# Row normalisation before the feed-forward stage moved from the Vector engine to GpSimd

A Trainium2 kernel in raw Bass, reviewed for correctness before it was run.

## The reference

~~~python
import numpy as np
import jax
import jax.numpy as jnp
def _softmax(x, axis=-1):
    return jax.nn.softmax(x, axis=axis)
def _gelu(x):
    return jax.nn.gelu(x, approximate=True)
def _silu(x):
    return jax.nn.silu(x)
def _sigmoid(x):
    return jax.nn.sigmoid(x)
def _layernorm(x, axis=-1, eps=1e-05):
    m = jnp.mean(x, axis=axis, keepdims=True)
    v = jnp.var(x, axis=axis, keepdims=True)
    return (x - m) / jnp.sqrt(v + eps)
def _scatter_add(tgt, idx, src, axis=0):
    return tgt.at[idx].add(src)
def _segment_sum(src, seg, n):
    return jax.ops.segment_sum(src, seg, n)
kernel_name = 'mk_flamingo_gated_d1_seqx_r4_1da69b'
def setup_inputs(seed: int=0):
    np.random.seed(seed)
    _w = jnp.asarray
    def _rec_inputs():
        import jax
        import jax.numpy as jnp
        _rk = jax.random.key(seed)
        x = -7.109e-05 + 0.9999 * jax.random.normal(jax.random.fold_in(_rk, 1), (4, 512, 512), jnp.float32)
        _lenS = 512 - jax.random.randint(jax.random.fold_in(_rk, 7), (4,), 0, max(1, 512 // 4) + 1, jnp.int32)
        _lenS2 = 512 - jax.random.randint(jax.random.fold_in(_rk, 8), (4,), 0, max(1, 512 // 4) + 1, jnp.int32)
        _ctx_512P = jax.random.normal(jax.random.fold_in(_rk, 11), (4, 16, 128), jnp.float32)
        _ctx_512c = jax.random.dirichlet(jax.random.fold_in(_rk, 511), 0.3 * jnp.ones((16,), jnp.float32), (4, 512))
        _ctx_512t = jnp.einsum('bsk,bkd->bsd', _ctx_512c, _ctx_512P)
        _ctx_512t = _ctx_512t * jax.lax.rsqrt(jnp.mean(jnp.square(_ctx_512t)) + 1e-12) * 0.953939
        ctx_512 = 2.81802e-05 + 1.00001 * (_ctx_512t + 0.3 * jax.random.normal(jax.random.fold_in(_rk, 611), (4, 512, 128), jnp.float32))
        _g = jax.random.normal(jax.random.fold_in(_rk, 9001), (2, 1), jnp.float32)
        _g = jnp.sign(_g) * jnp.maximum(jnp.abs(_g), 1.0) + (_g == 0) * 1.0
        g_xattn = _g[0]
        g_ffn = _g[1]
        return (x, ctx_512, g_xattn, g_ffn)
    x, ctx_512, g_xattn, g_ffn = _rec_inputs()
    def _L0_xattn_setup():
        import jax, jax.numpy as jnp
        import numpy as np
        EPS = 1e-06
        IMAGE_DIMS = 512
        key = jax.random.key(seed)
        k1, k2, k3 = jax.random.split(key, 3)
        B, I, J, D = (16, 512, 512, 128)
        p = jax.random.normal(k1, (B, I, J), dtype=jnp.float32)
        k_v = jax.random.normal(k2, (B, J, D), dtype=jnp.float32)
        W_k = jax.random.normal(k3, (D, D), dtype=jnp.float32) * (1.0 / np.sqrt(D))
        b_k = jnp.zeros((D,), dtype=jnp.float32)
        ln_gamma = jnp.ones((J,), dtype=jnp.float32)
        ln_beta = jnp.zeros((J,), dtype=jnp.float32)
        return {'p': p, 'k_v': k_v, 'W_k': W_k, 'b_k': b_k, 'ln_gamma': ln_gamma, 'ln_beta': ln_beta}
    _L0_xattn_all = _L0_xattn_setup()
    _L0_xattn_in = {k: v for k, v in _L0_xattn_all.items() if k in ('W_k', 'b_k', 'ln_gamma', 'ln_beta')}
    del _L0_xattn_all
    def _L0_ffn_setup():
        import jax, jax.numpy as jnp
        import numpy as np
        TOP_K = 2
        CAPACITY_FACTOR = 1.0
        def _ffn(x, w1, w2):
            h = x @ w1
            x1, x2 = jnp.split(h, 2, axis=-1)
            return x1 * jax.nn.silu(x2) @ w2
        key = jax.random.key(seed)
        ks = jax.random.split(key, 6)
        B, S, D, F, E_r, E_s = (4, 512, 512, 256, 7, 1)
        sc_in = 1.0 / np.sqrt(D)
        sc_mid = 1.0 / np.sqrt(F)
        return {'x': jax.random.normal(ks[0], (B, S, D), dtype=jnp.float32), 'gate_w': jax.random.normal(ks[1], (D, E_r), dtype=jnp.float32) * sc_in, 'expert_bias': jnp.zeros((E_r,), dtype=jnp.float32), 'shared_w1': jax.random.normal(ks[2], (E_s, D, 2 * F), dtype=jnp.float32) * sc_in, 'shared_w2': jax.random.normal(ks[3], (E_s, F, D), dtype=jnp.float32) * sc_mid, 'routed_w1': jax.random.normal(ks[4], (E_r, D, 2 * F), dtype=jnp.float32) * sc_in, 'routed_w2': jax.random.normal(ks[5], (E_r, F, D), dtype=jnp.float32) * sc_mid}
    _L0_ffn_all = _L0_ffn_setup()
    _L0_ffn_in = {k: v for k, v in _L0_ffn_all.items() if k in ('gate_w', 'expert_bias', 'shared_w1', 'shared_w2', 'routed_w1', 'routed_w2')}
    del _L0_ffn_all
    return {'x': x, 'ctx_512': ctx_512, 'g_xattn': g_xattn, 'g_ffn': g_ffn, 'L0_xattn_W_k': _L0_xattn_in['W_k'], 'L0_xattn_b_k': _L0_xattn_in['b_k'], 'L0_xattn_ln_gamma': _L0_xattn_in['ln_gamma'], 'L0_xattn_ln_beta': _L0_xattn_in['ln_beta'], 'L0_ffn_gate_w': _L0_ffn_in['gate_w'], 'L0_ffn_expert_bias': _L0_ffn_in['expert_bias'], 'L0_ffn_shared_w1': _L0_ffn_in['shared_w1'], 'L0_ffn_shared_w2': _L0_ffn_in['shared_w2'], 'L0_ffn_routed_w1': _L0_ffn_in['routed_w1'], 'L0_ffn_routed_w2': _L0_ffn_in['routed_w2']}
def reference(x, ctx_512, g_xattn, g_ffn, L0_xattn_W_k, L0_xattn_b_k, L0_xattn_ln_gamma, L0_xattn_ln_beta, L0_ffn_gate_w, L0_ffn_expert_bias, L0_ffn_shared_w1, L0_ffn_shared_w2, L0_ffn_routed_w1, L0_ffn_routed_w2):
    import jax
    import jax.numpy as jnp
    def _L0_xattn_ref(p, k_v, W_k, b_k, ln_gamma, ln_beta):
        import jax, jax.numpy as jnp
        import numpy as np
        EPS = 1e-06
        IMAGE_DIMS = 512
        kv = k_v @ W_k.T + b_k
        out = jnp.einsum('bij,bjd->bid', p, kv)
        scale = IMAGE_DIMS ** (-0.5)
        sim = jnp.einsum('bid,bjd->bij', out, kv) * scale
        mu = jnp.mean(sim, axis=-1, keepdims=True)
        var = jnp.var(sim, axis=-1, keepdims=True)
        sim = (sim - mu) * jax.lax.rsqrt(var + EPS) * ln_gamma + ln_beta
        attn = jax.nn.softmax(sim, axis=-1)
        return attn
    def _L0_ffn_ref(x, gate_w, expert_bias, shared_w1, shared_w2, routed_w1, routed_w2):
        import jax, jax.numpy as jnp
        import numpy as np
        TOP_K = 2
        CAPACITY_FACTOR = 1.0
        def _ffn(x, w1, w2):
            h = x @ w1
            x1, x2 = jnp.split(h, 2, axis=-1)
            return x1 * jax.nn.silu(x2) @ w2
        B, S, D = x.shape
        E_r = gate_w.shape[1]
        T = B * S
        capacity = max(1, int(CAPACITY_FACTOR * T / E_r))
        flat_x = x.reshape(T, D)
        shared_sum = jax.vmap(_ffn, in_axes=(None, 0, 0))(flat_x, shared_w1, shared_w2).sum(0)
        gate_logits = flat_x @ gate_w + expert_bias
        aff = jax.nn.sigmoid(gate_logits)
        _, topk_idx = jax.lax.top_k(aff, TOP_K)
        mask = (topk_idx[:, :, None] == jnp.arange(E_r)[None, None, :]).any(axis=1)
        score = jnp.where(mask, aff, -1.0).T
        _, sel_idx = jax.lax.top_k(score, capacity)
        kept = jnp.take_along_axis(mask.T, sel_idx, axis=1)
        w = jnp.where(kept, jnp.take_along_axis(aff.T, sel_idx, axis=1), 0.0)
        inp = flat_x[sel_idx]
        out = jax.vmap(_ffn)(inp, routed_w1, routed_w2)
        routed_sum = jnp.zeros_like(flat_x).at[sel_idx].add(out * w[:, :, None])
        return (shared_sum + routed_sum).reshape(B, S, D)
    x = x + jnp.tanh(g_xattn[0]) * _L0_xattn_ref(_layernorm(x, axis=-1), ctx_512, L0_xattn_W_k, L0_xattn_b_k, L0_xattn_ln_gamma, L0_xattn_ln_beta)
    x = x + jnp.tanh(g_ffn[0]) * _L0_ffn_ref(_layernorm(x, axis=-1), L0_ffn_gate_w, L0_ffn_expert_bias, L0_ffn_shared_w1, L0_ffn_shared_w2, L0_ffn_routed_w1, L0_ffn_routed_w2)
    return x
_drawn_inputs = setup_inputs
def setup_inputs(seed=0):
    import zlib
    import numpy as np
    out = dict(_drawn_inputs(seed))
    spreads = {'L0_xattn_b_k': (0.0, 2.0),
     'L0_xattn_ln_gamma': (1.0, 0.6),
     'L0_xattn_ln_beta': (0.0, 2.0),
     'L0_ffn_expert_bias': (0.0, 0.1)}
    factors = {'L0_xattn_W_k': 4.323}
    for name, (base, spread) in spreads.items():
        noise = np.random.default_rng([zlib.crc32(name.encode()), seed]).standard_normal(out[name].shape)
        drawn = base * np.exp(spread * noise) if base else spread * noise
        out[name] = jnp.asarray(drawn.astype(out[name].dtype))
    for name, factor in factors.items():
        out[name] = (out[name] * factor).astype(out[name].dtype)
    return out
~~~

## The kernel before

This version passed the check below.

Parts that the change does not touch are left out, as marked.

~~~python
from contextlib import ExitStack
import numpy as np
import concourse.bass as bass
from concourse import mybir
F32 = mybir.dt.float32
F32R = mybir.dt.float32r
BF16 = mybir.dt.bfloat16
I32 = mybir.dt.int32
U32 = mybir.dt.uint32
U8 = mybir.dt.uint8
ALU = mybir.AluOpType
ACT = mybir.ActivationFunctionType
AX = mybir.AxisListType
P = 128
NB = 4
S = 512
D = 512
C = 128
T = NB * S
TT = S // P
NT = T // P
KD = D // P
F = 256
E = 7
CAP = T // E
GE = -(-CAP // P)
GSZ = [min(P, CAP - g * P) for g in range(GE)]
SIM_SCALE2 = 512.0
EPS_SIM = 1e-6
EPS_LN = 1e-5
LEVELS = 4
NIBBLE = 16
CAND = NIBBLE - 1
ROUNDS = 2 * LEVELS
W1N, W2N = KD, 2
NV = 5
def build(nc, x, ctx_in, g_x, g_f, W_k, b_k, gamma, beta, gate_w, ebias, sw1, sw2, rw1, rw2, out):
    with ExitStack() as stack:
        def alloc(where, name, shape, dt=F32):
            return where.enter_context(nc.sbuf_tensor(name, shape, dt))
# ... lines 41 to 44 left out
        def sem(name):
            return stack.enter_context(nc.semaphore(name))
        bank = [stack.enter_context(nc.psum_tensor(f"bank{i}", [P, 512], F32)) for i in range(8)]
        h_dram = nc.dram_tensor("h_rows", [T, D], F32, kind="Internal").ap()
# ... lines 49 to 121 left out
        bnh = sb("bnh", [P, TT, 6])
        mvh = sb("mvh", [P, NT, 2])
        vh = sb("vh", [P, NT])
        rh = sb("rh", [P, NT])
        with ExitStack() as gathered_space:
            hgT = [pair(gathered_space, f"hgT{i}", [P, KD, CAP]) for i in range(2)]
            xg = [alloc(gathered_space, f"xg{i}", [P, GE - 1, D]) for i in range(2)]
            xg_tail = [alloc(gathered_space, f"xg_tail{i}", [P, D]) for i in range(2)]
        hT = [pair(stack, f"hT{i}", [P, KD, S]) for i in range(2)]
        with ExitStack() as attention:
            h = alloc(attention, "h", [P, TT, D])
            gw_raw = alloc(attention, "gw_raw", [P, KD, P])
            gw = alloc(attention, "gw", [P, KD, P], F32R)
            zT = alloc(attention, "zT", [P, S])
            prob = alloc(attention, "prob", [P, TT, S])
# ... lines 137 to 145 left out
            Wk_rows = alloc(attention, "Wk_rows", [P, C])
        w1r = [pair(stack, "w1r0", [P, KD, 2 * F]), w1s]
        w2r = [pair(stack, "w2r0", [P, 2, D]), w2s]
        w1_raw.append(sb("w1_raw1", [P, KD, 2 * F]))
        w2_raw.append(sb("w2_raw1", [P, 2, D]))
        with ExitStack() as choice:
            hot = alloc(choice, "hot", [P, 2, NB, P, TT], BF16)
            place = alloc(choice, "place", [P, NB, 2 * NV, GE, E * TT], BF16)
            hit = alloc(choice, "hit", [P, NB, E, CAND, TT], BF16)
            rowc = alloc(choice, "rowc", [P, 2, E, NT])
            ing = alloc(choice, "ing", [P, GE, E * NT], BF16)
            told = alloc(choice, "told", [P, 2 * NV, E * NT], BF16)
        with ExitStack() as late:
            yr = [alloc(late, f"yr{i}", [P, GE, D]) for i in range(2)]
        block = stack.enter_context(nc.Block())
        ld_wk, ld_bk, ld_gates, ld_gb, ld_eb, ld_gw = (sem(n) for n in
            ("ld_wk", "ld_bk", "ld_gates", "ld_gb", "ld_eb", "ld_gw"))
        ld_ctx = [sem(f"ld_ctx{i}") for i in range(NB)]
        ld_x = [sem(f"ld_x{i}") for i in range(NB)]
        ld_w1 = [sem(f"ld_w1_{i}") for i in range(2)]
        ld_w2 = [sem(f"ld_w2_{i}") for i in range(2)]
        xg_clear = sem("xg_clear")
        st_h = sem("st_h")
        st_x = [sem(f"st_x{i}") for i in range(NB)]
        st_y = [sem(f"st_y{i}") for i in range(2)]
        gath = [[sem(f"gath{i}_{g}") for g in range(GE)] for i in range(2)]
        scat = [sem(f"scat{i}") for i in range(2)]
        y_landed = sem("y_landed")
        c_pool, c_iota, c_wk, c_wkT, c_tanh, c_gw = (sem(n) for n in
            ("c_pool", "c_iota", "c_wk", "c_wkT", "c_tanh", "c_gw"))
        w1_hi, w1_lo, w2_hi, w2_lo = (sem(n) for n in ("w1_hi", "w1_lo", "w2_hi", "w2_lo"))
        p_ctxT, p_xT, p_kvT, p_kvc, p_outT, p_S = (sem(n) for n in
            ("p_ctxT", "p_xT", "p_kvT", "p_kvc", "p_outT", "p_S"))
        e_ctxT, e_xT, e_kvT, e_kvcT, e_kvc, e_outT = (sem(n) for n in
            ("e_ctxT", "e_xT", "e_kvT", "e_kvcT", "e_kvc", "e_outT"))
        e_ssq, e_vs, e_rs, e_scaled, e_logit, e_exp, e_vh, e_rh, e_h = (sem(n) for n in
            ("e_ssq", "e_vs", "e_rs", "e_scaled", "e_logit", "e_exp", "e_vh", "e_rh", "e_h"))
        p_hT, p_zT, p_z, p_x2, p_x1, p_y = (sem(n) for n in ("p_hT", "p_zT", "p_z", "p_x2", "p_x1", "p_y"))
        e_hi, e_hT, e_zT, e_z, e_th, e_u, e_g, e_ghi, e_glo, e_y = (sem(n) for n in
            ("e_hi", "e_hT", "e_zT", "e_z", "e_th", "e_u", "e_g", "e_ghi", "e_glo", "e_y"))
        r_sig, r_one, r_told, r_hit, r_cnt, r_flags, r_flagsP, r_hot, r_slot, r_idx, r_weight = (sem(n) for n in
            ("r_sig", "r_one", "r_told", "r_hit", "r_cnt", "r_flags", "r_flagsP", "r_hot", "r_slot", "r_idx", "r_weight"))
        q_hgT, q_x2, q_x1, q_y = (sem(n) for n in ("q_hgT", "q_x2", "q_x1", "q_y"))
        f_hi, f_hgT, f_th, f_u, f_g, f_ghi, f_glo, f_y = (sem(n) for n in
            ("f_hi", "f_hgT", "f_th", "f_u", "f_g", "f_ghi", "f_glo", "f_y"))
        def bc(ap, shape):
            return ap.broadcast_to(shape)
        counts = bank[7][:, 0:E * CAND]
        zps = bank[7][:, :].rearrange("p (t e) -> p t e", e=P)
        LO = 32
        total_ps = bank[7][:, 0:2 * E * NT]
        prefix_ps = bank[7][:, 2 * E * NT:4 * E * NT]
        slots_ps = bank[5][:, 0:NV * GE * E]
        FRONT = (4, 5, 6, 7, 4, 5, 6, 7)
        CTX, X0, KEYS, X1, X2, KVC, X3, ATTEND = range(8)
        X_AT = (X0, X1, X2, X3)
        ROWS_BANK = ((4, 5, 6, 4), (6, 4, 5, 6), (5, 6, 4, 5), (0, 1, 2, 3))
        UP_BANK = (((5, 6), (4, 5)), ((4, 5), (6, 4)), ((6, 4), (5, 6)), ((4, 5), (6, 4)))
        def front_bank(i):
            return bank[FRONT[i]]
        def rows_T(f):
            return hT[f % 2]
        def rows_T_bank(f, k):
            return bank[ROWS_BANK[f][k]]
        def hidden_bank(f, half, part):
            return bank[UP_BANK[f][half][part]]
        def tile_of(t):
            return xs[:, t, :]
        def of(b):
            return slice(b * TT, (b + 1) * TT)
        RING = (4, 5, 6, 7, 2, 3)
        PIECES = 4 + GE
# ... lines 218 to 229 left out
        def _(sp):
# ... lines 231 to 235 left out
            def load_x(b):
                sp.dma_start(xs[:, of(b), :], x_rows[b]).then_inc(ld_x[b], 16)
            def load_raw(i, w1, w2):
                sp.dma_start(w1_raw[i][:, :, :], w1.rearrange("(k p) f -> p k f", p=P)).then_inc(ld_w1[i], 16)
# ... lines 240 to 242 left out
            def store_rows(b):
                sp.wait_ge(e_h, b + 1)
                sp.dma_start(h_rows[b], h[:, :, :]).then_inc(st_h, 16)
                sp.dma_start(out_rows[b], xs[:, of(b), :]).then_inc(st_x[b], 16)
            load_ctx(0)
            sp.dma_start(Wk_rows[:, :], W_k).then_inc(ld_wk, 16)
# ... lines 249 to 262 left out
            store_rows(2)
            sp.wait_ge(e_logit, NT)
            load_weights(1)
            store_rows(3)
# ... lines 267 to 271 left out
        def _(pe):
            def transpose(out_ap, in_ap, n=P):
                return nc.tensor.transpose(out_ap, in_ap, ident[0:n, 0:n])
            def product(out_ap, pieces, first=True, final=True):
# ... lines 276 to 278 left out
                return last
            def both(p, *at):
                return p[0][at], p[1][at]
            A = slice(None)
# ... lines 283 to 315 left out
            def scores(b):
                pe.wait_ge(e_outT, b + 1)
                if b > 0:
                    pe.wait_ge(e_scaled, TT * b)
                for t in range(TT):
                    nc.tensor.matmul(bank[t][:, :], outT[:, t * P:(t + 1) * P], kvcT[:, :], start=True, stop=True).then_inc(p_S, 1)
            def rows_back(f, k):
                pe.wait_ge(e_h, f + 1)
                for t in range(TT):
                    last = transpose(rows_T_bank(f, k)[:, t * P:(t + 1) * P], h[:, t, k * P:(k + 1) * P])
                last.then_inc(p_hT, 1)
            def gate(f):
                for k in range(KD):
                    pe.wait_ge(e_hT, KD * f + k + 1)
                    for part in range(2):
                        last = nc.tensor.matmul(bank[7][:, :], gw[:, k, :], rows_T(f)[part][:, k, :],
# ... lines 332 to 338 left out
            def up(f, half, part):
                col = slice((1 - part) * F + half * P, (1 - part) * F + half * P + P)
                product(hidden_bank(f, half, part)[:, :], [(both(w1s, A, k, col), both(rows_T(f), A, k, A))
                                                           for k in range(KD)]).then_inc((p_x2, p_x1)[part], 1)
            def down(f, t):
                col = slice(t * P, (t + 1) * P)
# ... lines 345 to 425 left out
            pe.wait_ge(w2_lo, W2N)
            pe.wait_ge(e_scaled, NT - 3)
            down(0, 0)
            logits(2)
            for t in range(1, TT):
                pe.wait_ge(e_scaled, NT - 3 + t)
                down(0, t)
            up(2, 0, 0)
# ... lines 434 to 442 left out
            def count(r):
                for q in range(NB):
                    pe.wait_ge(r_hit, NB * r + q + 1)
                    for t in range(TT):
                        last = nc.tensor.matmul(counts, ones[:, :], hit[:, q, :, :, t],
# ... lines 448 to 498 left out
            def gathered(e, pieces):
                for k in pieces:
                    for g in range(GE):
                        if k == 0:
                            pe.wait_ge(gath[e % 2][g], 16 * (e // 2 + 1))
                        if k == 0 and g == 0:
                            pe.wait_ge(f_hgT, KD * e - 1)
                        if k > 1 and g == 0:
                            pe.wait_ge(f_hgT, KD * e + k - 1)
                        last = rows_cols(e, g, k, P)
                    last.then_inc(q_hgT, 1)
            def routed_up(e, half, part):
# ... lines 511 to 520 left out
                product(up_bank(e, half, part)[:, 0:CAP], [(both(w, A, k, col), both(hgT[e % 2], A, k, A))
                                                           for k in range(KD)]).then_inc((q_x2, q_x1)[part], 1)
            def routed_down(e, g, half):
                if half == 0:
# ... lines 525 to 533 left out
                if half == 1:
                    last.then_inc(q_y, 1)
            pe.wait_ge(e_y, TT * NB)
            gathered_first()
            for e in range(E):
                pe.wait_ge(f_hgT, KD * e + KD)
                pe.wait_ge(w1_lo, W1N * (e + 2))
                routed_up(e, 0, 0)
# ... lines 542 to 558 left out
        def _(act):
# ... lines 560 to 568 left out
            for at in (0, LO):
                act.dma_start(gw_raw[:, :, at:at + E], gate_w.rearrange("(k p) e -> p k e", p=P)).then_inc(ld_gw, 16)
            def copy(dst, src):
                return nc.scalar.activation(dst, src, ACT.Copy)
# ... lines 573 to 608 left out
            def squares(b):
                for t in range(TT):
                    act.wait_ge(p_S, TT * b + t + 1)
                    nc.scalar.activation(ys[t // 2][:, t % 2, :], bank[t][:, :], ACT.Square,
                                         accum_out=ssq[:, b * TT + t:b * TT + t + 1]).then_inc(e_ssq, 1)
            def exps(b, tiles):
                for t in tiles:
                    act.wait_ge(e_logit, TT * b + t + 1)
                    nc.scalar.activation(prob[:, t, :], prob[:, t, :], ACT.Exp, bias=nmax[:, t:t + 1], scale=-1.0,
                                         accum_out=esum[:, t:t + 1]).then_inc(e_exp, 1)
            def rows_upper(f):
                for k in range(KD):
                    act.wait_ge(p_hT, KD * f + k + 1)
                    copy(rows_T(f)[0][:, k, :], rows_T_bank(f, k)[:, :]).then_inc(e_hi, 1)
            def gate_logits(f):
# ... lines 624 to 710 left out
            gate_logits(3)
            act.wait_ge(e_z, NB)
            nc.scalar.activation(wt[:, :, :].rearrange("p e t -> p (e t)"), z[:, :, :].rearrange("p e t -> p (e t)"),
                                 ACT.Tanh, scale=0.5).then_inc(r_sig, 1)
            for t in range(TT):
                shared_rows(1, t)
            act.wait_ge(st_h, 16 * NB)
            upper_expert_w1(0, (0, 1))
            gate_tanh(2, 1)
# ... lines 720 to 729 left out
            def gathered_upper(e, k):
                act.wait_ge(q_hgT, KD * e + k + 1)
                copy(hgT[e % 2][0][:, k, :], rows_bank(e, k)[:, 0:CAP]).then_inc(f_hi, 1)
            def routed_tanh(e, half):
# ... lines 734 to 746 left out
            act.wait_ge(r_weight, 1)
            for k in range(KD):
                gathered_upper(0, k)
            for e in range(E):
# ... lines 751 to 774 left out
        def _(pool):
            g_ = nc.gpsimd
            g_.memset(gw_raw[:, :, :], 0.0).then_inc(c_gw, 1)
            g_.memset(ident[:, :], 0.0)
            g_.memset(ones[:, :], 1.0).then_inc(c_pool, 1)
            g_.memset(minus[:, :], -1.0)
            g_.memset(mhalf[:, :], -0.5).then_inc(c_pool, 1)
            g_.drain()
            g_.affine_select(out=ident[:, :], in_=ident[:, :], compare_op=ALU.not_equal, fill=1.0, base=0,
                             pattern=[[-1, P]], channel_multiplier=1).then_inc(c_pool, 1)
            g_.affine_select(out=later[:, :], in_=minus[:, :], compare_op=ALU.is_ge, fill=0.0, base=0,
                             pattern=[[-1, P]], channel_multiplier=1).then_inc(c_pool, 1)
            g_.iota(prefi[:, :, 0], [[-1, E]], base=E, channel_multiplier=0).then_inc(c_iota, 1)
            g_.iota(row_i[:, :], [[0, 1]], base=0, channel_multiplier=1).then_inc(c_iota, 1)
            g_.iota(tile_i[:, :], [[1, NT]], base=0, channel_multiplier=0).then_inc(c_iota, 1)
            for step, dst in ((NIBBLE, high), (1, low)):
                g_.iota(dst[:, :, :], [[step, CAND], [0, TT]], base=step, channel_multiplier=0,
                        allow_small_or_imprecise_dtypes=True).then_inc(c_iota, 1)
            g_.iota(group[:, :, :], [[1, GE], [0, E * NT]], base=0, channel_multiplier=0,
                    allow_small_or_imprecise_dtypes=True).then_inc(c_iota, 1)
            g_.iota(iota_s[:, :, :], [[1, P], [0, TT]], base=1, channel_multiplier=0,
                    allow_small_or_imprecise_dtypes=True).then_inc(c_iota, 1)
            def inverse_root_scores(b):
                pool.wait_ge(e_vs, b + 1)
                g_.tensor_tensor(rs[:, of(b)], vs[:, of(b)], mhalf[:, :], ALU.pow).then_inc(e_rs, 1)
            def inverse_root_rows(b):
                pool.wait_ge(e_vh, b + 1)
                g_.tensor_tensor(rh[:, of(b)], vh[:, of(b)], mhalf[:, :], ALU.pow).then_inc(e_rh, 1)
            def lower_w1(n, w, pieces):
                for k in pieces:
                    pool.wait_ge(w1_hi, W1N * n + k + 1)
                    g_.tensor_tensor(w[1][:, k, :], w1_raw[0][:, k, :], w[0][:, k, :].bitcast(F32), ALU.subtract).then_inc(w1_lo, 1)
            def lower_w2(n, w, pieces):
                for k in pieces:
                    pool.wait_ge(w2_hi, W2N * n + k + 1)
                    g_.tensor_tensor(w[1][:, k, :], w2_raw[0][:, k, :], w[0][:, k, :].bitcast(F32), ALU.subtract).then_inc(w2_lo, 1)
            def add_to_out(f, half):
                i = 2 * f + half
                if half == 0:
                    pool.wait_ge(st_x[f], 16)
                pool.wait_ge(e_y, 2 * i + 2)
                g_.dma_start(out_rows[f, :, 2 * half:2 * half + 2, :], ys[i % 2][:, :, :], accum_op=ALU.add).then_inc(st_y[i % 2], 16)
            lower_w1(0, w1s, (0, 1))
            inverse_root_scores(0)
            lower_w1(0, w1s, (2, 3))
            lower_w2(0, w2s, (0, 1))
            for b in range(NB - 1):
                inverse_root_rows(b)
                inverse_root_scores(b + 1)
            inverse_root_rows(NB - 1)
            add_to_out(0, 0)
            add_to_out(0, 1)
            pool.wait_ge(r_one, 1)
            def tell(n, ap):
                told_n = told[:, :, :].rearrange("p (c n) (e t) -> p n c e t", n=NV, t=NT)[:, n, :, :, :]
                return g_.tensor_tensor(told_n, one[:, :, :, :], ap, ALU.mult)
            tell(0, bc(tile_f[:, :].unsqueeze(1).unsqueeze(1), [P, 2, E, NT]))
            tell(1, bc(row_f[:, :].unsqueeze(1).unsqueeze(1), [P, 2, E, NT]))
            pool.wait_ge(r_sig, 1)
            g_.tensor_scalar(wt[:, :, :], wt[:, :, :], 0.5, 0.5, ALU.mult, ALU.add)
            g_.drain()
            g_.tensor_scalar(wt[:, :, :], wt[:, :, :], gt[:, 1:2], None, ALU.mult)
            g_.drain()
            for i in range(3):
                g_.tensor_copy(wpart[:, :, :], wt[:, :, :])
                g_.drain()
                last = tell(2 + i, bc(wpart[:, :, :].unsqueeze(1), [P, 2, E, NT]))
                g_.tensor_tensor(wt[:, :, :], wt[:, :, :], wpart[:, :, :], ALU.subtract)
                g_.drain()
            last.then_inc(r_told, 1)
            add_to_out(1, 0)
            add_to_out(1, 1)
            lower_w1(1, w1r[0], range(W1N))
            lower_w2(1, w2r[0], range(W2N))
            pool.wait_ge(p_x1, 2 * NB)
            for i in range(2):
                g_.memset(xg_tail[i][:, :], 0.0).then_inc(xg_clear, 1)
            add_to_out(2, 0)
            add_to_out(2, 1)
            pool.wait_ge(st_h, 16 * NB)
            pool.wait_ge(xg_clear, 2)
            pool.wait_ge(r_idx, 1)
            def index(e, g):
                return bass.IndirectOffsetOnAxis(ap=tok[0:GSZ[g], g * E + e:g * E + e + 1].bitcast(U32), axis=0)
# ... lines 859 to 868 left out
            for i in range(2):
                pool.wait_ge(st_y[i], 16 * NB)
            for e in range(E):
                if e + 2 < E:
                    pool.wait_ge(q_hgT, KD * e + KD)
                    gather(e + 2)
                if e >= 1:
                    pool.wait_ge(scat[(e - 1) % 2], 16 * GE * ((e - 1) // 2 + 1))
                    g_.sem_inc(y_landed, 1)
                for g in range(GE):
                    pool.wait_ge(f_y, GE * e + g + 1)
                    g_.indirect_dma_start(rows, index(e, g), yr[e % 2][0:GSZ[g], g, :], None, bounds_check=T - 1,
                                          compute_op=ALU.add).then_inc(scat[e % 2], 16)
            for i in range(2):
                pool.wait_ge(scat[i], 16 * GE * len(range(i, E, 2)))
        @block.vector
        def _(dve):
            v = nc.vector
            def settle():
                return v.drain()
            def x_stats(b):
                dve.wait_ge(ld_x[b], 16)
                for t in range(TT):
                    v.bn_stats(bnx[:, t, :], tile_of(b * TT + t))
                settle()
                for t in range(TT):
                    v.bn_aggr(mvx[:, t, :], bnx[:, t, :])
                settle()
                v.tensor_scalar(vq[:, of(b)], mvx[:, :, 1], EPS_LN, EPS_SIM * SIM_SCALE2, ALU.add, ALU.mult)
                settle()
            def centre_keys(b):
                dve.wait_ge(e_kvT, b + 1)
                v.tensor_scalar(kvsum[:, :], kvsum[:, :], 1.0 / S, None, ALU.mult)
                settle()
                v.tensor_scalar(kvcT[:, :], kvT[:, :], kvsum[:, 0:1], None, ALU.subtract).then_inc(e_kvcT, 1)
            def score_variance(b):
                dve.wait_ge(e_ssq, TT * b + TT)
                v.scalar_tensor_tensor(vs[:, of(b)], ssq[:, of(b)], 1.0 / S, vq[:, of(b)], ALU.mult, ALU.add).then_inc(e_vs, 1)
            def scale_scores(b):
                dve.wait_ge(e_rs, b + 1)
                for t in range(TT):
                    at = b * TT + t
                    v.scalar_tensor_tensor(prob[:, t, :], bank[t][:, :], rs[:, at:at + 1], gamma_b[:, :],
                                           ALU.mult, ALU.mult).then_inc(e_scaled, 1)
            def negative_logits():
                settle()
                for t in range(TT):
                    v.tensor_tensor_reduce(out=prob[:, t, :], in0=prob[:, t, :], in1=beta_b[:, :], scale=-1.0,
                                           scalar=3.0e38, op0=ALU.add, op1=ALU.min,
                                           accum_out=nmax[:, t:t + 1]).then_inc(e_logit, 1)
            def add_attention(b):
                dve.wait_ge(e_exp, TT * b + TT)
                v.reciprocal(coef[:, :], esum[:, :])
                settle()
                v.tensor_scalar(coef[:, :], coef[:, :], gt[:, 0:1], None, ALU.mult)
                settle()
                for t in range(TT):
                    v.scalar_tensor_tensor(tile_of(b * TT + t), prob[:, t, :], coef[:, t:t + 1], tile_of(b * TT + t),
                                           ALU.mult, ALU.add)
                settle()
            def row_stats(b):
                for t in range(TT):
                    v.bn_stats(bnh[:, t, :], tile_of(b * TT + t))
                settle()
                for t in range(TT):
                    v.bn_aggr(mvh[:, b * TT + t, :], bnh[:, t, :])
                settle()
                v.tensor_scalar(vh[:, of(b)], mvh[:, of(b), 1], EPS_LN, None, ALU.add).then_inc(e_vh, 1)
            def normalise(b):
                dve.wait_ge(e_rh, b + 1)
                if b > 0:
                    dve.wait_ge(p_hT, KD * b)
                    dve.wait_ge(st_h, 16 * b)
                for t in range(TT):
                    at = b * TT + t
                    last = v.tensor_scalar(h[:, t, :], tile_of(at), mvh[:, at, 0:1], rh[:, at:at + 1], ALU.subtract, ALU.mult)
                last.then_inc(e_h, 1)
            def rows_lower(f):
                for k in range(KD):
                    dve.wait_ge(e_hi, KD * f + k + 1)
                    v.tensor_tensor(rows_T(f)[1][:, k, :], rows_T_bank(f, k)[:, :], rows_T(f)[0][:, k, :].bitcast(F32),
                                    ALU.subtract).then_inc(e_hT, 1)
            def take_logits(f):
                dve.wait_ge(p_z, f + 1)
                v.tensor_tensor(zsum[:, :, :], zps[:, :, 0:E], bc(eb[:, :].unsqueeze(1), [P, TT, E]), ALU.add)
                settle()
                v.tensor_tensor(z[:, :, of(f)].rearrange("p e t -> p t e"), zps[:, :, LO:LO + E], zsum[:, :, :], ALU.add).then_inc(e_z, 1)
            def gate_first(f, half):
                dve.wait_ge(e_th, 2 * f + half + 1)
                v.scalar_tensor_tensor(th[:, half, :], th[:, half, :], 1.0, hidden_bank(f, half, 0)[:, :], ALU.add, ALU.mult).then_inc(e_u, 1)
            def gate_second(f, half):
                dve.wait_ge(p_x1, 2 * f + half + 1)
                v.scalar_tensor_tensor(gf[:, half, :], th[:, half, :], 0.5, hidden_bank(f, half, 1)[:, :], ALU.mult, ALU.mult).then_inc(e_g, 1)
            def gate_lower(f, half):
                dve.wait_ge(e_ghi, 2 * f + half + 1)
                v.tensor_tensor(gT[f % 2][1][:, half, :], gf[:, half, :], gT[f % 2][0][:, half, :].bitcast(F32), ALU.subtract).then_inc(e_glo, 1)
            centre_keys(0)
            x_stats(0)
            x_stats(1)
            dve.wait_ge(c_iota, 7)
            v.tensor_copy(pref[:, :, :], prefi[:, :, :])
            v.tensor_copy(row_f[:, :], row_i[:, :])
            v.tensor_copy(tile_f[:, :], tile_i[:, :])
            v.memset(nofirst[:, :, :, :], 1.0)
            settle()
            v.memset(nofirst[:, :, :, 0:1], 0.0)
            score_variance(0)
            x_stats(2)
            centre_keys(1)
            dve.wait_ge(ld_gb, 32)
            scale_scores(0)
            negative_logits()
            x_stats(3)
            dve.wait_ge(c_gw, 2)
            v.tensor_tensor(gw[:, :, LO:LO + E], gw_raw[:, :, LO:LO + E], gw[:, :, 0:E].bitcast(F32), ALU.subtract).then_inc(c_gw, 1)
            dve.wait_ge(c_tanh, 1)
            add_attention(0)
            row_stats(0)
            score_variance(1)
            scale_scores(1)
            centre_keys(2)
            normalise(0)
            negative_logits()
            rows_lower(0)
            dve.wait_ge(ld_eb, 16)
            take_logits(0)
            add_attention(1)
            row_stats(1)
            gate_first(0, 0)
            settle()
            gate_second(0, 0)
            score_variance(2)
            scale_scores(2)
            centre_keys(3)
            normalise(1)
            negative_logits()
            gate_lower(0, 0)
            gate_first(0, 1)
            settle()
            gate_second(0, 1)
            rows_lower(1)
            gate_lower(0, 1)
            take_logits(1)
            add_attention(2)
            row_stats(2)
            gate_first(1, 0)
            settle()
            gate_second(1, 0)
            score_variance(3)
            scale_scores(3)
            normalise(2)
            negative_logits()
            gate_lower(1, 0)
            gate_first(1, 1)
            settle()
            gate_second(1, 1)
            rows_lower(2)
            gate_lower(1, 1)
            take_logits(2)
            add_attention(3)
            row_stats(3)
            gate_first(2, 0)
            normalise(3)
            rows_lower(3)
            gate_second(2, 0)
            gate_lower(2, 0)
            take_logits(3)
            settle()
            v.tensor_scalar(signs[:, :, :], z[:, :, :].bitcast(I32), 31, -2 ** 31, ALU.arith_shift_right, ALU.bitwise_or)
            settle()
            v.tensor_tensor(ordered[:, :, :], z[:, :, :].bitcast(I32), signs[:, :, :], ALU.bitwise_xor)
            def per_token(ap):
                return bc(ap.unsqueeze(1), [P, E, NT])
            def choose(src, dst):
                v.tensor_reduce(m1[:, :], src[:, :, :].rearrange("p e t -> p t e"), AX.X, ALU.max)
                settle()
                v.tensor_tensor(eq[:, :, :], src[:, :, :], per_token(m1[:, :]), ALU.is_equal)
                settle()
                v.tensor_tensor(key[:, :, :], eq[:, :, :], bc(pref[:, :, :], [P, E, NT]), ALU.mult)
                settle()
                v.tensor_reduce(m1[:, :], key[:, :, :].rearrange("p e t -> p t e"), AX.X, ALU.max)
                settle()
                v.tensor_tensor(dst, key[:, :, :], per_token(m1[:, :]), ALU.is_equal)
                settle()
            choose(z, one[:, 0, :, :])
            v.scalar_tensor_tensor(z2[:, :, :], one[:, 0, :, :], -3.0e38, z[:, :, :], ALU.mult, ALU.add)
            settle()
            choose(z2, one[:, 1, :, :])
            v.tensor_tensor(mask[:, :, :], one[:, 0, :, :], one[:, 1, :, :], ALU.add).then_inc(r_one, 1)
            settle()
            v.tensor_tensor(plane[:, :, :, :].rearrange("p l e t -> p l (e t)"),
                            ordered[:, :, :].bitcast(U8).rearrange("p e (t l) -> p l (e t)", l=LEVELS),
                            bc(mask[:, :, :].rearrange("p e t -> p (e t)").unsqueeze(1), [P, LEVELS, E * NT]), ALU.mult)
            settle()
            def per_expert(ap):
                return bc(ap.unsqueeze(2), [P, E, NT])
            def find_digit(r, scores, thresholds, step):
                for q in range(NB):
                    ts = slice(q * TT, (q + 1) * TT)
                    v.tensor_tensor(hit[:, q, :, :, :], bc(scores[:, :, ts].unsqueeze(2), [P, E, CAND, TT]),
# ... lines 1069 to 1083 left out
                if r == 7:
                    gate_lower(3, 1)
                dve.wait_ge(r_cnt, r + 1)
                v.tensor_scalar(reach[:, :, :].rearrange("p e c -> p (e c)"), counts, float(CAP), float(step), ALU.is_ge, ALU.mult)
                settle()
                v.tensor_reduce(digit[:, :], reach[:, :, :], AX.X, ALU.add)
# ... lines 1090 to 1106 left out
            def flat(ap):
                return ap.rearrange("p a e t -> p (a e t)")
            dve.wait_ge(r_flagsP, 1)
            v.tensor_tensor_scan(flat(cum[:, :, :, :]), flat(nofirst[:, :, :, :]), total_ps, 0.0, ALU.mult, ALU.add)
            settle()
# ... lines 1112 to 1131 left out
            v.tensor_reduce(srow[:, :, :], rowc[:, :, :, :].rearrange("p c e t -> p c t e"), AX.X, ALU.max)
            dve.wait_ge(r_told, 1)
            told_et = told[:, :, :].rearrange("p n (e t) -> p n e t", t=NT)
            ing_et = ing[:, :, :].rearrange("p g (e t) -> p g e t", t=NT)
# ... lines 1136 to 1141 left out
            for c in range(2):
# ... lines 1143 to 1145 left out
                last.then_inc(r_hot, 1)
            dve.wait_ge(r_slot, 1)
            v.tensor_copy(slots[:, :, :].rearrange("p n g -> p (n g)"), slots_ps)
            settle()
            v.scalar_tensor_tensor(tok[:, :], slots[:, 0, :], float(P), slots[:, 1, :], ALU.mult, ALU.add).then_inc(r_idx, 1)
            v.tensor_tensor(wsum[:, :], slots[:, 2, :], slots[:, 3, :], ALU.add)
            settle()
            v.tensor_tensor(wslot[:, :], wsum[:, :], slots[:, 4, :], ALU.add).then_inc(r_weight, 1)
            def gathered_lower(e, k):
                dve.wait_ge(f_hi, KD * e + k + 1)
                v.tensor_tensor(hgT[e % 2][1][:, k, :], rows_bank(e, k)[:, 0:CAP], hgT[e % 2][0][:, k, :].bitcast(F32),
                                ALU.subtract).then_inc(f_hgT, 1)
            def lower_w1(e, pieces):
                for k in pieces:
                    dve.wait_ge(w1_hi, W1N * (e + 1) + k + 1)
                    v.tensor_tensor(w1r[e % 2][1][:, k, :], w1_raw[e % 2][:, k, :], w1r[e % 2][0][:, k, :].bitcast(F32),
                                    ALU.subtract).then_inc(w1_lo, 1)
            def lower_w2(e, pieces):
                for k in pieces:
                    dve.wait_ge(w2_hi, W2N * (e + 1) + k + 1)
                    v.tensor_tensor(w2r[e % 2][1][:, k, :], w2_raw[e % 2][:, k, :], w2r[e % 2][0][:, k, :].bitcast(F32),
                                    ALU.subtract).then_inc(w2_lo, 1)
            def routed_first(e, half):
                dve.wait_ge(f_th, 2 * e + half + 1)
                v.scalar_tensor_tensor(th[:, half, 0:CAP], th[:, half, 0:CAP], 1.0, up_bank(e, half, 0)[:, 0:CAP],
                                       ALU.add, ALU.mult).then_inc(f_u, 1)
            def routed_second(e, half):
                dve.wait_ge(q_x1, 2 * e + half + 1)
                v.scalar_tensor_tensor(gf[:, half, 0:CAP], th[:, half, 0:CAP], 0.5, up_bank(e, half, 1)[:, 0:CAP],
                                       ALU.mult, ALU.mult).then_inc(f_g, 1)
            def routed_gate_lower(e, half):
                dve.wait_ge(f_ghi, 2 * e + half + 1)
                v.tensor_tensor(gT[e % 2][1][:, half, 0:CAP], gf[:, half, 0:CAP], gT[e % 2][0][:, half, 0:CAP].bitcast(F32),
                                ALU.subtract).then_inc(f_glo, 1)
            dve.wait_ge(w2_lo, 2 * W2N)
            lower_w1(1, range(W1N))
            lower_w2(1, range(W2N))
# ... lines 1183 to 1209 left out
_INS = ["x", "ctx_512", "g_xattn", "g_ffn", "L0_xattn_W_k", "L0_xattn_b_k", "L0_xattn_ln_gamma",
        "L0_xattn_ln_beta", "L0_ffn_gate_w", "L0_ffn_expert_bias", "L0_ffn_shared_w1",
        "L0_ffn_shared_w2", "L0_ffn_routed_w1", "L0_ffn_routed_w2"]
def kernel(**inputs):
# ... lines 1214 to 1217 left out
    for name in _INS:
        a = np.ascontiguousarray(inputs[name])
        arrays[f"in_{name}"] = a
        args.append(nc.dram_tensor(f"in_{name}", a.shape, mybir.dt.from_np(a.dtype), kind="ExternalInput").ap())
    args.append(nc.dram_tensor("out_0", (NB, S, D), F32, kind="ExternalOutput").ap())
# ... lines 1223 to 1226 left out
~~~

## The change

The pre-FFN layernorm apply, `h = (x - mean) * rstd`, leaves the crowded Vector stream and runs on GpSimd, directly behind the GpSimd `pow` that produces `rh`. The cross-engine handoff through `e_rh` disappears and a local drain takes its place. GpSimd takes over the reuse waits on `h` (`p_hT`, `st_h`) and signals `e_h`. For batch 0 the next score root is issued ahead of the normalise, so the Vector engine's `scale_scores(1)` is not held up.

~~~diff
--- before.py
+++ after.py
@@ -177,10 +177,10 @@
         p_ctxT, p_xT, p_kvT, p_kvc, p_outT, p_S = (sem(n) for n in
             ("p_ctxT", "p_xT", "p_kvT", "p_kvc", "p_outT", "p_S"))
         e_ctxT, e_xT, e_kvT, e_kvcT, e_kvc, e_outT = (sem(n) for n in
             ("e_ctxT", "e_xT", "e_kvT", "e_kvcT", "e_kvc", "e_outT"))
-        e_ssq, e_vs, e_rs, e_scaled, e_logit, e_exp, e_vh, e_rh, e_h = (sem(n) for n in
-            ("e_ssq", "e_vs", "e_rs", "e_scaled", "e_logit", "e_exp", "e_vh", "e_rh", "e_h"))
+        e_ssq, e_vs, e_rs, e_scaled, e_logit, e_exp, e_vh, e_h = (sem(n) for n in
+            ("e_ssq", "e_vs", "e_rs", "e_scaled", "e_logit", "e_exp", "e_vh", "e_h"))
         p_hT, p_zT, p_z, p_x2, p_x1, p_y = (sem(n) for n in ("p_hT", "p_zT", "p_z", "p_x2", "p_x1", "p_y"))
         e_hi, e_hT, e_zT, e_z, e_th, e_u, e_g, e_ghi, e_glo, e_y = (sem(n) for n in
             ("e_hi", "e_hT", "e_zT", "e_z", "e_th", "e_u", "e_g", "e_ghi", "e_glo", "e_y"))
         r_sig, r_one, r_told, r_hit, r_cnt, r_flags, r_flagsP, r_hot, r_slot, r_idx, r_weight = (sem(n) for n in
@@ -798,9 +798,18 @@
                 pool.wait_ge(e_vs, b + 1)
                 g_.tensor_tensor(rs[:, of(b)], vs[:, of(b)], mhalf[:, :], ALU.pow).then_inc(e_rs, 1)
             def inverse_root_rows(b):
                 pool.wait_ge(e_vh, b + 1)
-                g_.tensor_tensor(rh[:, of(b)], vh[:, of(b)], mhalf[:, :], ALU.pow).then_inc(e_rh, 1)
+                g_.tensor_tensor(rh[:, of(b)], vh[:, of(b)], mhalf[:, :], ALU.pow)
+                g_.drain()
+            def normalise(b):
+                if b > 0:
+                    pool.wait_ge(p_hT, KD * b)
+                    pool.wait_ge(st_h, 16 * b)
+                for t in range(TT):
+                    at = b * TT + t
+                    last = g_.tensor_scalar(h[:, t, :], tile_of(at), mvh[:, at, 0:1], rh[:, at:at + 1], ALU.subtract, ALU.mult)
+                last.then_inc(e_h, 1)
             def lower_w1(n, w, pieces):
                 for k in pieces:
                     pool.wait_ge(w1_hi, W1N * n + k + 1)
                     g_.tensor_tensor(w[1][:, k, :], w1_raw[0][:, k, :], w[0][:, k, :].bitcast(F32), ALU.subtract).then_inc(w1_lo, 1)
@@ -817,12 +826,17 @@
             lower_w1(0, w1s, (0, 1))
             inverse_root_scores(0)
             lower_w1(0, w1s, (2, 3))
             lower_w2(0, w2s, (0, 1))
-            for b in range(NB - 1):
+            inverse_root_rows(0)
+            inverse_root_scores(1)
+            normalise(0)
+            for b in (1, 2):
                 inverse_root_rows(b)
+                normalise(b)
                 inverse_root_scores(b + 1)
             inverse_root_rows(NB - 1)
+            normalise(NB - 1)
             add_to_out(0, 0)
             add_to_out(0, 1)
             pool.wait_ge(r_one, 1)
             def tell(n, ap):
@@ -933,17 +947,8 @@
                 for t in range(TT):
                     v.bn_aggr(mvh[:, b * TT + t, :], bnh[:, t, :])
                 settle()
                 v.tensor_scalar(vh[:, of(b)], mvh[:, of(b), 1], EPS_LN, None, ALU.add).then_inc(e_vh, 1)
-            def normalise(b):
-                dve.wait_ge(e_rh, b + 1)
-                if b > 0:
-                    dve.wait_ge(p_hT, KD * b)
-                    dve.wait_ge(st_h, 16 * b)
-                for t in range(TT):
-                    at = b * TT + t
-                    last = v.tensor_scalar(h[:, t, :], tile_of(at), mvh[:, at, 0:1], rh[:, at:at + 1], ALU.subtract, ALU.mult)
-                last.then_inc(e_h, 1)
             def rows_lower(f):
                 for k in range(KD):
                     dve.wait_ge(e_hi, KD * f + k + 1)
                     v.tensor_tensor(rows_T(f)[1][:, k, :], rows_T_bank(f, k)[:, :], rows_T(f)[0][:, k, :].bitcast(F32),
@@ -986,9 +991,8 @@
             row_stats(0)
             score_variance(1)
             scale_scores(1)
             centre_keys(2)
-            normalise(0)
             negative_logits()
             rows_lower(0)
             dve.wait_ge(ld_eb, 16)
             take_logits(0)
@@ -999,9 +1003,8 @@
             gate_second(0, 0)
             score_variance(2)
             scale_scores(2)
             centre_keys(3)
-            normalise(1)
             negative_logits()
             gate_lower(0, 0)
             gate_first(0, 1)
             settle()
@@ -1015,9 +1018,8 @@
             settle()
             gate_second(1, 0)
             score_variance(3)
             scale_scores(3)
-            normalise(2)
             negative_logits()
             gate_lower(1, 0)
             gate_first(1, 1)
             settle()
@@ -1027,9 +1029,8 @@
             take_logits(2)
             add_attention(3)
             row_stats(3)
             gate_first(2, 0)
-            normalise(3)
             rows_lower(3)
             gate_second(2, 0)
             gate_lower(2, 0)
             take_logits(3)
~~~

## The check

The check is the build for the chip, then a run in the instruction-level simulator with its race detector on. The run must end, and the outputs must be finite and agree with the reference within bounds. The ways it can end:

A. it passes
B. a data race: two accesses to the same memory (SBUF, PSUM or DRAM) that nothing orders, a PSUM bank conflict among them
C. a semaphore race: a wait that different increments can meet, or an increment or clear that is not ordered with a wait and can change what the wait sees
D. deadlock or hang: instructions wait on each other for ever, whether the build finds the cycle, the simulator stops, or the run times out
E. NaN or inf turns up in an output or on the way
F. wrong values: finite, but they differ from the reference by more than the check allows
G. a read of memory that was never written or still holds another tile's data, or an access out of bounds
H. the build refuses the kernel: no space, an operand or instruction that the hardware rules do not allow, or a check of the builder such as low-precision accumulation
I. the chip stops the program with an error

## The review, before the run

**Inputs of the new GpSimd `normalise`.** It reads `xs`, `mvh` and `rh`.
- `xs` is finished by `add_attention(b)`, which ends in `settle()`. `mvh` is followed by `settle()` before the `vh` instruction that increments `e_vh`. GpSimd waits `e_vh >= b + 1`, so both are visible.
- `rh` is written by GpSimd and followed by `g_.drain()`, the same idiom the `wt` chain uses. Batch 0 has `inverse_root_scores(1)` in between, which is harmless.
- `mvh`, `vh` and `rh` have a separate slice per batch, so `row_stats(b+1)` touches no byte being read.

**Writes to `h`.** The readers of batch b-1 are the PE transposes and the SP store.
- The waits `p_hT >= KD*b` and `st_h >= 16*b` moved along unchanged. Only one `st_h` store is in flight at a time, because `store_rows(b)` needs `e_h >= b + 1`.
- `e_h` rises once per batch, from GpSimd only, on the last of four in-order instructions. PE and SP still wait `f + 1` and `b + 1`.
- `w1r[0][0]` appears to reuse the space of `h`. ACT writes it after `st_h >= 16*NB`, which follows the last write of `h` through `e_h` and the store.

**Deadlock.** GpSimd now blocks on `p_hT` and `st_h` before `inverse_root_scores(2)` and `(3)`.
- `p_hT >= 4` holds by the time `e_vh` is 2, since `rows_lower(0)` precedes `row_stats(1)` on Vector. The same argument gives 8 before `e_vh` 3 and 12 before `e_vh` 4.
- `st_h` 16, 32 and 48 need only the SP stores, which need earlier `e_h` values.
- `normalise(0)` waits for `e_vs` 2. That comes from `score_variance(1)`, which already preceded the old `normalise(0)`.
- `add_to_out(0, ..)` already stood behind `e_vh` 4. No cycle appears.

**What `e_h` no longer implies.** This deserves the least trust. When Vector raised `e_h`, it also proved earlier Vector reads of PSUM:
- `e_h` 1 covered `scale_scores(1)`.
- `e_h` 2 covered `gate_second(0,0)`, which reads bank 6. `rows_back(1,0)` writes bank 6.
- `e_h` 3 covered `gate_second(1,0)` on bank 5, which `rows_back(2,0)` writes, and all of `scale_scores(3)`.
- `e_h` 4 covered `gate_first(2,0)`, and through `e_th` the ACT work before it. `rows_back(3,k)` writes banks 0 to 3.

Now `e_h` 2, 3 and 4 imply only `row_stats` of the batch and what precedes it. `rows_back` itself waits only on `e_h`, so PE call sites must carry their own `e_g`, `e_u` and `e_y` waits; most are not shown.

The visible code favours explicit waits. `down(0, t)` waits `e_scaled` at `NT - 3 + t`, although the old `e_h` 3 already implied all 16. The old `normalise` waited `p_hT` although `rows_lower` implied it. Later `rows_back(1, k)` calls need `gate_first(0,1)` and `gate_second(0,1)`, which came after the old `normalise(1)`, so explicit waits must exist nearby. For banks 0 to 3 in batch 3, `scale_scores(3)` still precedes `e_vh` 4.

For batch 0, the front stage's attention product should already need the evacuated `xT` and `kvc`, which would cover banks 4 to 6.

**Vector's lost waits.** `rows_lower(f)` gets its order from `e_hi`, behind ACT and `p_hT`. No later Vector write in the code shown needs `st_h` or `e_rh`.

**Legality and numerics.**
- All operands are in SBUF, so the rule in the PSUM page of the Trainium skill that GpSimd cannot touch PSUM is kept.
- GpSimd `tensor_scalar` with a pointer scalar is already used for `wt`; two fp32 pointers are the same form.
- The arithmetic is unchanged, so routing should not shift.
- All four Vector calls and the visible `e_rh` uses are gone.

Chances: A 70, B 20, C 1, D 4, E 1, F 1, G 1, H 2, I 0.

Forecast: A

## The result

The version failed with a data race.

~~~text
RaceCondition: Single-core race (core 0)
READ(th) without proper synchronization with prior op WRITE(th) which is DVE instruction #193, but this READ is only synchronized with DVE instructions through #192.
Prior Instruction I-2769 : DVE TensorScalarPtr wait:S[e_th]>=5 out=[dt.float32@th_set:[[1024, 128], [1, 512]]] in=[dt.float32@th_set:[[1024, 128], [1, 512]], 1, dt.float32@bank6_set:[[512, 128], [1, 512]]] op0=AluOpType.add reverse0=False op1=AluOpType.mult reverse1=False apply_transpose=False is_tensor_scalar_addr=False is_scalar_tensor_tensor=True is_tensor_tensor_scan=False negate_second_output=False  update:S[e_u]++1
Current Instruction I-2779 : DVE TensorScalarPtr wait:S[p_x1]>=5 out=[dt.float32@gf_set:[[1024, 128], [1, 512]]] in=[dt.float32@th_set:[[1024, 128], [1, 512]], 0.5, dt.float32@bank4_set:[[512, 128], [1, 512]]] op0=AluOpType.mult reverse0=False op1=AluOpType.mult reverse1=False apply_transpose=False is_tensor_scalar_addr=False is_scalar_tensor_tensor=True is_tensor_tensor_scan=False negate_second_output=False  update:S[e_g]++1
~~~

## The repair

A later version passed the same check. Against the failing version:

~~~diff
--- before.py
+++ after.py
@@ -1025,18 +1025,19 @@
             settle()
             gate_second(1, 1)
             rows_lower(2)
             gate_lower(1, 1)
             take_logits(2)
             add_attention(3)
             row_stats(3)
             gate_first(2, 0)
             rows_lower(3)
+            settle()
             gate_second(2, 0)
             gate_lower(2, 0)
             take_logits(3)
             settle()
             v.tensor_scalar(signs[:, :, :], z[:, :, :].bitcast(I32), 31, -2 ** 31, ALU.arith_shift_right, ALU.bitwise_or)
             settle()
             v.tensor_tensor(ordered[:, :, :], z[:, :, :].bitcast(I32), signs[:, :, :], ALU.bitwise_xor)
             def per_token(ap):
                 return bc(ap.unsqueeze(1), [P, E, NT])
~~~

## Why

**The two instructions.** The waits in the message identify them. `gate_first(f, half)` waits `e_th` for `2 * f + half + 1`, and 5 gives f = 2, half = 0. `gate_second` waits `p_x1` by the same formula, also 5. `UP_BANK[2][0]` is `(6, 4)`, which matches bank6 in the first instruction and bank4 in the second. So `gate_first(2, 0)` writes `th[:, 0, :]` and `gate_second(2, 0)` reads it, both on the Vector engine. The checker does not accept program order on the Vector engine as proof that the write has landed.

**Why the version before passed.** Its Vector stream was `row_stats(3)`, `gate_first(2, 0)`, `normalise(3)`, `rows_lower(3)`, `gate_second(2, 0)`, with no `settle()` between the two gate steps. The order came from a loop through two other engines, PE and ACT:
1. `normalise(3)` on Vector, issued after `gate_first(2, 0)`, raised `e_h` to 4.
2. `rows_back(3, 0)` on PE waits `e_h` for 4 and raises `p_hT` to 13.
3. `rows_upper(3)` on ACT waits `p_hT` for 13 and raises `e_hi` to 13.
4. `rows_lower(3)` on Vector waits `e_hi` for `KD * 3 + 0 + 1` = 13.

Once that wait was met, Vector was ordered behind its own `normalise(3)`, and so behind `gate_first(2, 0)`. The reader of `th` came after it.

**What the change did.** `normalise(3)` now runs on GpSimd and starts from `pool.wait_ge(e_vh, b + 1)` in `inverse_root_rows(3)`. The last Vector increment of `e_vh` is the `vh` instruction that ends `row_stats(3)`, and the next Vector instruction is `gate_first(2, 0)`. The loop still returns to `rows_lower(3)` through `e_hi`, but it now proves Vector work only up to that `vh` instruction. The message has the same boundary: the write is DVE instruction #193 and the read is "only synchronized with DVE instructions through #192". The read's own `p_x1` wait adds no cover, by the same message.

The other visible gate pairs, (0,0), (0,1), (1,0) and (1,1), each have `settle()` between the two steps. The (2,0) pair was the one that relied on `normalise(3)` lying in between.

**The repair.** The single added `settle()` after `rows_lower(3)` is a Vector drain before `gate_second(2, 0)`. It finishes every earlier Vector instruction, `gate_first(2, 0)` included, so it restores the missing order itself and is a cure, not a silencing. It is the only line in the diff, so nothing in it is unrelated. GpSimd keeps `normalise`, and that version passed. A `dve.wait_ge(e_u, 5)` at the same place should also serve (not run).

**Not settled.** The PE and ACT call sites for f = 3 and the gate steps in the left-out lines are not printed. The loop above rests on the function bodies and on the message. No run shows whether the values would have been wrong.

## On a chip

Probably no harm in practice. The page "VectorE: DVE Perf Modes" of the Trainium skill measured stale reads between two consecutive Vector instructions with no semaphore, and found that one intervening Vector instruction removes them; here the four instructions of `rows_lower(3)` lie in between. Those measurements covered other instruction forms and nothing in the code guaranteed the order, so this is not proof that the chip is safe.

## The review in hindsight

The review reached the broken link and then followed it to the wrong reader. It wrote that "`e_h` 4 covered `gate_first(2,0)`" and that `e_h` now implies "only `row_stats` of the batch and what precedes it", which is the exact boundary the tool reports. In that section it then asked only what PE would lose.

The step that fell short is in "Vector's lost waits": "No later Vector write in the code shown needs `st_h` or `e_rh`." That sentence is not contradicted by the result, but it covers writes only, and only the waits removed outright. The review did not ask what the surviving `e_hi` wait used to prove about Vector's own earlier instructions, nor look for a Vector read after a Vector write across the removed call.

The printed code showed it. After the change the sequence is `gate_first(2, 0)`, `rows_lower(3)`, `gate_second(2, 0)`, with `th` written and then read and no `settle()`, while the four earlier visible pairs all have one. Letter B was given 20, but the doubts the review set out concerned PSUM banks that PE rewrites, not `th`.

## What to carry to other kernels

When an instruction that raises a semaphore moves to another engine, list what that increment proved about the engine it left, including for that engine itself when the signal returns through others. Then look on the old engine for every write followed by a read across the removed call, and require between them a drain, or a wait that cannot be met until the write has completed; here the `e_hi` and `p_x1` waits stood in between and did not do that. One pair that lacks the drain its siblings all have may be leaning on the moved instruction.
